# A change to a kernel

A Trainium2 kernel in Tile for eight cores. Each change is traced through the code before it is run; then its result is given, and at the end why.

## The inputs

From the reference program:

~~~python
kernel_name = 'mk_cond_resid_d2_seqx_r2_06663a'
~~~

The reference program's inputs, by name, type and shape, before any split over the cores:

~~~text
x: bfloat16 [32, 128, 512]
cond_2048: bfloat16 [32, 1024]
L0_cond_q_weight: bfloat16 [512, 512]
L0_cond_k_weight: bfloat16 [512, 512]
L0_cond_v_weight: bfloat16 [512, 512]
L0_cond_w_weight: bfloat16 [512, 512]
L0_cond_u_weight: bfloat16 [512, 512]
L1_cond_W_in: bfloat16 [2048, 512]
L1_cond_W_conv: bfloat16 [1024, 1, 4]
L1_cond_b_conv: bfloat16 [1024]
L1_cond_ln_g: bfloat16 [1024]
L1_cond_ln_b: bfloat16 [1024]
L1_cond_W_xproj: bfloat16 [48, 1024]
L1_cond_W_dt: bfloat16 [16, 16]
L1_cond_b_dt: bfloat16 [16]
L1_cond_A_log: bfloat16 [16]
L1_cond_D: bfloat16 [1024]
L1_cond_W_out: bfloat16 [512, 1024]
~~~

## The kernel

This version passes the check below.

~~~python
from concourse import mybir, bass
from concourse.dve_ops import TENSOR_ADD_SAT
dt = mybir.dt
ALU = mybir.AluOpType
AF = mybir.ActivationFunctionType
AX = mybir.AxisListType
BF, F32, F16, I32 = dt.bfloat16, dt.float32, dt.float16, dt.int32
ET = mybir.EngineType
P = 128
B = 4
T = 128
NTOK = B * T
CH = 16
NCH = T // CH
TL = 32
NM = T // TL
NT = TL * B
def input_shard_spec():
    d8 = ("core_a", "core_b", "hbm")
    return {"x": (d8, None, None), "cond_2048": (d8, None)}
def kernel(tc, ins, outs):
    nc = tc.nc
    out = outs[0]
    sb_cm = tc.sbuf_pool(name="sb", bufs=1)
    ps_cm = tc.psum_pool(name="ps", bufs=1)
    with sb_cm as sb, ps_cm as ps, nc.allow_low_precision(reason="0/1 masks, max rounded to bf16"):
        cur = [sb]
        def S(shape, d, name, tag=None, bufs=1):
            return cur[0].tile(shape, d, name=name, tag=tag or name, bufs=bufs)
        cnt = [0]
        ROT = ["mm", "w", "mm", "y", "mm", "w", "mm", "y"]
        NB = {"mm": 4, "w": 2, "y": 2}
        def PS(shape, d=F32, tag=None):
            if tag is None:
                tag = ROT[cnt[0] % 8]
                cnt[0] += 1
            return ps.tile(shape, d, name="ps_" + tag, tag=tag, bufs=NB[tag])
        mm = nc.tensor.matmul
        V, G, A = nc.vector, nc.gpsimd, nc.scalar
        ms = tc.manual_schedule(engines={ET.PE, ET.Activation, ET.DVE, ET.Pool})
        ms.__enter__()
        A.preload_act_table_set("natural_log_exp_and_others")
        cnd = S([P, 1024], BF, "cnd")
        WT = {"w": S([P, 4, 512], BF, "WTw")}
        WinT = S([P, 4, 2048], BF, "WinT")
        WxT = S([P, 8, 48], BF, "WxT")
        WoT = S([P, 8, 512], BF, "WoT")
        vecr = S([P, P], BF, "vecr")
        wxdt = S([16, 1024], BF, "wxdt")
        wcn = S([8, 512], BF, "wcn")
        outT = S([P, 4, T, B], BF, "outT")
        tu2 = S([P, 4, T, B], BF, "tu2")
        V.memset(vecr[:], 0.0)
        l0 = tc.sbuf_pool(name="l0", bufs=1)
        lp = l0.__enter__()
        x_sb = lp.tile([P, B, 512], BF, name="x_sb")
        cn4 = lp.tile([B, 1024], BF, name="cn4")
        nc.sync.dma_start(out=cn4[:], in_=ins["cond_2048"][:, :])
        nc.sync.dma_start(out=x_sb[:], in_=ins["x"].rearrange("b t h -> t b h"))
        for k in ("q", "k", "v", "u", "w"):
            if k != "w":
                WT[k] = lp.tile([P, 4, 512], BF, name="WT" + k)
            nc.sync.dma_start_transpose(out=WT[k][:], in_=ins[f"L0_cond_{k}_weight"][:, :])
        for i, k in enumerate(("ln_g", "ln_b", "D", "b_conv")):
            nc.sync.dma_start(out=vecr[8 * i:8 * i + 8, :], in_=ins["L1_cond_" + k].rearrange("(j p) -> j p", p=P))
        nc.sync.dma_start(out=vecr[32:33, 0:16], in_=ins["L1_cond_A_log"].rearrange("(a d) -> a d", a=1))
        nc.sync.dma_start(out=vecr[33:34, 0:16], in_=ins["L1_cond_b_dt"].rearrange("(a d) -> a d", a=1))
        nc.sync.dma_start(out=vecr[64:80, 0:16], in_=ins["L1_cond_W_dt"][:, :])
        nc.sync.dma_start(out=wxdt[:], in_=ins["L1_cond_W_xproj"][32:48, :])
        nc.sync.dma_start(out=wcn[:], in_=ins["L1_cond_W_conv"].rearrange("(j p) o k -> j (p o k)", p=P))
        nc.sync.dma_start_transpose(out=WinT[:], in_=ins["L1_cond_W_in"][:, :])
        nc.sync.dma_start_transpose(out=WxT[:], in_=ins["L1_cond_W_xproj"][:, :])
        nc.sync.dma_start_transpose(out=WoT[:], in_=ins["L1_cond_W_out"][:, :])
        onesf = S([P, P], F32, "onesf")
        V.memset(onesf[:], 1.0)
        V.memset(cnd[:], 0.0)
        identf = S([P, P], F32, "identf")
        G.affine_select(out=identf[:], in_=onesf[:], pattern=[[-1, P]], base=0, channel_multiplier=1,
                        compare_op=ALU.is_equal, fill=0.0)
        ident = S([P, P], BF, "ident")
        V.tensor_copy(ident[:], identf[:])
        V.tensor_copy(cnd[0:B, :], cn4[:])
        onesm = S([P, P], BF, "onesm")
        V.memset(onesm[:], 1.0 / 1024)
        m8 = S([P, 2, 4], BF, "m8")
        tmask = S([P, CH], F32, "tmask")
        pair = S([P, 2, 64], F32, "pair")
        selc = S([P, 4], BF, "selc")
        sel = S([P, 4, P], BF, "sel")
        rep = S([16, 8, 16], BF, "rep")
        m32 = S([P, 32], F32, "m32")
        one1 = S([1, 1], F32, "one1")
        V.memset(one1[:], 1.0)
        bias2 = S([P, 1024], BF, "bias2")
        G.memset(bias2[:], 0.0)
        hot = S([P, B], BF, "hot")
        phalf = S([P, 2], F32, "phalf")
        V.memset(phalf[:], 0.5)
        negm = []
        for b in range(B):
            n = S([P, 4, 32], BF, f"negm{b}")
            V.memset(n[:], 0.0)
            negm.append(n)
        V.tensor_reduce(selc[:], identf[:].rearrange("p (j r) -> p r j", j=4)[:, 0:4, :], axis=AX.X, op=ALU.add)
        V.tensor_reduce(m8[:], identf[:].rearrange("p (b h d) -> p h b d", b=4, h=2), axis=AX.X, op=ALU.add)
        V.tensor_reduce(tmask[:], identf[:].rearrange("p (h t b) -> p t h b", h=2, b=4), axis=AX.XY, op=ALU.add)
        for h in range(2):
            V.tensor_reduce(pair[:, h, :], identf[:].rearrange("p (h n) -> p n h", h=2), axis=AX.X, op=ALU.add)
        V.tensor_reduce(m32[:], identf[:].rearrange("p (b n) -> p n b", b=4), axis=AX.X, op=ALU.add)
        G.tensor_copy(sel[:], selc[:].unsqueeze(2).to_broadcast([P, 4, P]))
        V.tensor_tensor(hot[:], ident[:, 0:B], ident[:, 4:5].to_broadcast([P, B]), op=ALU.add)
        G.tensor_copy(rep[:], ident[0:16, 0:16].unsqueeze(1).to_broadcast([16, 8, 16]))
        cur[0] = lp
        xn0T = S([P, 4, B, T], BF, "xn0T")
        xT = S([P, 4, T, B], BF, "xT")
        mv0 = S([P, B, 2], F32, "mv0")
        sq = {}
        pcT = PS([P, 8, B])
        for j in range(8):
            mm(pcT[:, j, :], cnd[:, 128 * j:128 * j + 128], ident[:, 0:B], start=True, stop=True)
        s2 = S([P, 8, B], BF, "s2")
        A.activation(s2[:], pcT[:], AF.Square)
        cTa = sb.tile([P, 8, B], F32, name="cTa")
        A.copy(cTa[:], pcT[:])
        xs = []
        cbs = []
        for b in range(B):
            pc = PS([P, 512])
            mm(pc[:], ident[:, b:b + 1].to_broadcast([P, P]), cnd[:, 0:512], start=True, stop=True)
            cb = S([P, 512], BF, "cb", bufs=4)
            A.copy(cb[:], pc[:])
            cbs.append(cb)
        st0 = []
        for b in range(B):
            x_ = S([P, 512], BF, f"xs{b}")
            (V if b < 2 else G).tensor_tensor(x_[:], x_sb[:, b, :], cbs[b][:], op=ALU.mult)
            xs.append(x_)
            st0.append(S([P, 6], F32, "st0", bufs=4))
            if b > 0:
                V.bn_stats(st0[b - 1][:], xs[b - 1][:])
        V.bn_stats(st0[3][:], xs[3][:])
        for b in range(B):
            V.bn_aggr(mv0[:, b, :], st0[b][:])
        ve0 = S([P, B], F32, "ve0")
        V.tensor_scalar_add(ve0[:], mv0[:, :, 1], 1e-5)
        def square(k, e):
            g_ = k in ("u", "w")
            sq[k] = S([P, 4, 512], BF, "sq" + k, tag="sqg" if g_ else "sqw", bufs=2 if g_ else 3)
            if e is A:
                A.activation(sq[k][:], WT[k][:], AF.Square)
            else:
                e.tensor_tensor(sq[k][:], WT[k][:], WT[k][:], op=ALU.mult)
        for b in range(B):
            pt = PS([P, 4, P], BF)
            for j in range(4):
                nc.tensor.transpose(pt[:, j, :], x_sb[:, b, 128 * j:128 * j + 128], ident[:])
            A.copy(xT[:, :, :, b], pt[:])
        ln0 = S([P, B], F32, "ln0")
        A.activation(ln0[:], ve0[:], AF.Ln)
        rs0 = S([P, B], F32, "rs0")
        A.activation(rs0[:], ln0[:], AF.Exp, scale=-0.5)
        def warm(n, cols=512):
            p = PS([P, 512])
            for _ in range(n):
                mm(p[:, 0:cols], ident[:], cnd[:, 0:cols], start=True, stop=True)
        warm(8)
        xn0s = []
        for b in range(B):
            xn0 = S([P, 512], BF, "xn0", bufs=4)
            V.tensor_scalar(xn0[:], xs[b][:], mv0[:, b, 0:1], rs0[:, b:b + 1], op0=ALU.subtract, op1=ALU.mult)
            xn0s.append(xn0)
        for b in range(B):
            pt = PS([P, 4, P], BF)
            for j in range(4):
                nc.tensor.transpose(pt[:, j, :], xn0s[b][:, 128 * j:128 * j + 128], ident[:])
            if b % 2 == 1:
                A.copy(xn0T[:, :, b, :], pt[:])
            else:
                V.tensor_copy(xn0T[:, :, b, :], pt[:])
        square("q", V)
        square("k", V)
        square("v", A)
        square("u", G)
        square("w", G)
        dcs = {}
        def dcoef_mm(ks):
            pd = PS([P, len(ks), 4, B])
            for i, k in enumerate(ks):
                o0 = 0 if k in ("q", "k", "v") else 4
                for ob in range(4):
                    for j in range(4):
                        mm(pd[:, i, ob, :], sq[k][:, j, 128 * ob:128 * ob + 128], s2[:, o0 + j, :], start=(j == 0), stop=(j == 3))
            return pd
        def dcoef_ev(ks, nm, pd):
            n = len(ks)
            de = S([P, n, 4, B], F32, "de" + nm)
            V.tensor_scalar_add(de[:], pd[:], 1e-8)
            dl = S([P, n, 4, B], F32, "dl" + nm)
            A.activation(dl[:], de[:], AF.Ln)
            dd = sb.tile([P, n, 4, B], F32, name="dd" + nm)
            A.activation(dd[:], dl[:], AF.Exp, scale=-0.5)
            for i, k in enumerate(ks):
                dcs[k] = dd[:, i]
        qT = S([P, 4, B, T], BF, "qT")
        kT = S([P, 4, B, T], BF, "kT")
        vsT = S([P, 4, T, B], BF, "vsT")
        vaug = S([P, B, 16, 33], BF, "vaug")
        G.memset(vaug[:, :, :, 32:33], 1.0)
        dqk = S([P, 4, B], F32, "dqk")
        sv = S([P, 4, B], F32, "sv")
        def proj(k, ob):
            p = PS([P, B, T])
            for j in range(4):
                mm(p[:], WT[k][:, j, 128 * ob:128 * ob + 128], xn0T[:, j, :, :], start=(j == 0), stop=(j == 3))
            return p
        def lprep():
            cur[0] = sb
            pv = PS([P, P], BF)
            nc.tensor.transpose(pv[:], vecr[:], ident[:])
            vecb = S([P, 80], BF, "vecb")
            A.copy(vecb[:], pv[:, 0:80])
            pwc = PS([P, 4, 8], BF)
            for k in range(4):
                nc.tensor.transpose(pwc[:, k, :], wcn[:, :].rearrange("j (p k) -> j k p", k=4)[:, k, :], ident[0:8, 0:8])
            wconv = S([P, 4, 8], BF, "wconv")
            A.copy(wconv[:], pwc[:])
            pab = PS([P, 2])
            mm(pab[:], rep[:].rearrange("p a b -> p (a b)"), vecb[0:16, 32:34], start=True, stop=True)
            ab = S([P, 2], F32, "ab")
            A.copy(ab[:], pab[:])
            dcv = S([P, 8, 4, P], BF, "dcv")
            for j in range(8):
                G.tensor_tensor(dcv[:, j, :, :], ident[:].unsqueeze(1).to_broadcast([P, 4, P]),
                                wconv[:, :, j].unsqueeze(2).to_broadcast([P, 4, P]), op=ALU.mult)
            dgm = S([P, 8, P], BF, "dgm")
            G.tensor_tensor(dgm[:], ident[:].unsqueeze(1).to_broadcast([P, 8, P]),
                            vecb[:, 0:8].unsqueeze(2).to_broadcast([P, 8, P]), op=ALU.mult)
            cur[0] = lp
            return vecb, wconv, ab, dcv, dgm
        def bprep():
            swt = S([P, 8], F32, "swt")
            V.tensor_reduce(swt[:], wconv[:].rearrange("p k j -> p j k"), axis=AX.X, op=ALU.add)
            bt2 = S([P, 8, 5], BF, "bt2")
            V.tensor_tensor(bt2[:, :, 0:4], cTa[:], swt[:].unsqueeze(2).to_broadcast([P, 8, B]), op=ALU.mult)
            V.tensor_copy(bt2[:, :, 4], vecb[:, 24:32])
            return bt2
        def bprep2():
            pb2 = PS([P, 1024], BF)
            for j in range(8):
                nc.tensor.transpose(pb2[0:5, 128 * j:128 * j + 128], bt2[:, j, :], ident[:])
            A.copy(bias2[0:5, :], pb2[0:5, :])
        for ob in range(4):
            pk_ = proj("k", ob)
            pq_ = proj("q", ob)
            if ob == 0:
                pd = dcoef_mm(("q", "k"))
                dcoef_ev(("q", "k"), "qk", pd)
                V.scalar_tensor_tensor(dqk[:], dcs["q"], 32.0 ** -0.5, dcs["k"], op0=ALU.mult, op1=ALU.mult)
            if ob == 2:
                pd = dcoef_mm(("v",))
                dcoef_ev(("v",), "v", pd)
                V.tensor_tensor(sv[:], dcs["v"], cTa[:, 4:8, :], op=ALU.mult)
            A.copy(kT[:, ob, :, :], pk_[:])
            V.tensor_tensor(qT[:, ob, :, :], pq_[:], dqk[:, ob, :].unsqueeze(2).to_broadcast([P, B, T]), op=ALU.mult)
            if ob == 1:
                vecb, wconv, ab, dcv, dgm = lprep()
                bt2 = bprep()
            if ob == 2:
                dcoef_ev(("u", "w"), "uw", dcoef_mm(("u", "w")))
        def smax(b):
            ps4 = [PS([P, 4, P]) for _ in range(4)]
            for i in range(4):
                for j in range(4):
                    r = slice(32 * j, 32 * j + 32)
                    mm(ps4[j][:, i, :], qT[r, i, b, :], kT[r, i, b, :], start=True, stop=True)
            return ps4
        def smred(b, ps4, js=range(4)):
            for j in js:
                V.tensor_reduce(negm[b][:, j, 0:4], ps4[j][:], axis=AX.X, op=ALU.max, negate=True)
        nmTs = {}
        def nmt(b):
            pn = PS([P, P], BF)
            nc.tensor.transpose(pn[:], negm[b][:].rearrange("p j r -> p (j r)"), ident[:])
            nmT = S([P, P], BF, "nmT", bufs=2)
            V.tensor_copy(nmT[:], pn[:])
            nmTs[b] = nmT
        def vproj(ob):
            p = proj("v", ob)
            for b in range(B):
                A.activation(vsT[:, ob, :, b], p[:, b, :], AF.Copy, scale=sv[:, ob, b:b + 1])
        smred(0, smax(0))
        vproj(0)
        vproj(1)
        smred(1, smax(1))
        vproj(2)
        nmt(0)
        sm2 = smax(2)
        vproj(3)
        smred(2, sm2, (0, 1))
        nmt(1)
        smred(2, sm2, (2, 3))
        cur[0] = sb
        bbc = S([P, 512], BF, "bbc")
        dbc = S([P, 512], BF, "dbc")
        for tl, k in ((bbc, "ln_b"), (dbc, "D")):
            for h in range(2):
                nc.sync.dma_start(out=tl[64 * h:64 * h + 64, :],
                                  in_=ins["L1_cond_" + k].rearrange("(h f) -> h f", h=2)[h:h + 1, :].to_broadcast([64, 512]))
        wr = S([P, 8, 3, 16], BF, "wr")
        wg = S([P, 8, 3, 16], BF, "wg")
        wg4 = S([P, 8, 3, P], BF, "wg4")
        def wprep():
            pw = PS([P, 8, 16])
            for j in range(8):
                mm(pw[:, j, :], wxdt[:, 128 * j:128 * j + 128], vecb[0:16, 64:80], start=True, stop=True)
            G.tensor_copy(wr[:, :, 0:2, :].rearrange("p a q d -> p a (q d)"), WxT[:, :, 0:32])
            A.copy(wr[:, :, 2, :], pw[:])
            G.tensor_tensor(wg[:].rearrange("p a q d -> p a (q d)"), wr[:].rearrange("p a q d -> p a (q d)"),
                            vecb[:, 0:8].unsqueeze(2).to_broadcast([P, 8, 48]), op=ALU.mult)
            G.tensor_copy(wg4[:].rearrange("p a q (r d) -> p (a q) r d", d=16),
                          wg[:].rearrange("p a q d -> p (a q) d").unsqueeze(2).to_broadcast([P, 24, 8, 16]))
        cst = S([P, 4], F32, "cst")
        acol = S([P, 1], F32, "acol")
        def cprep():
            pk = PS([P, 3, 32])
            for j in range(8):
                mm(pk[:].rearrange("p q (h d) -> p q h d", h=2), vecb[:, 8 + j:9 + j].to_broadcast([P, P]), wr[:, j, :, :].unsqueeze(2).to_broadcast([P, 3, 2, 16]), start=(j == 0), stop=(j == 7))
            pkm = S([P, 3, 32], F32, "pkm")
            V.tensor_tensor(pkm[:], pk[:], m32[:].unsqueeze(1).to_broadcast([P, 3, 32]), op=ALU.mult)
            V.tensor_reduce(cst[:, 0:3], pkm[:], axis=AX.X, op=ALU.add)
            V.tensor_tensor(cst[:, 3:4], cst[:, 2:3], ab[:, 1:2], op=ALU.add)
        wprep()
        cur[0] = lp
        def vtr(b):
            pt = PS([P, 16, 32], BF)
            for ob in range(4):
                nc.tensor.transpose(pt[:, 4 * ob:4 * ob + 4, :].rearrange("p a d -> p (a d)"), vsT[:, ob, :, b], ident[:])
            V.tensor_copy(vaug[:, b, :, 0:32], pt[:])
        def upart(ob):
            p = PS([P, T, B])
            for j in range(4):
                mm(p[:], WT["u"][:, j, 128 * ob:128 * ob + 128], vsT[:, j, :, :], start=(j == 0), stop=(j == 3))
            tv = S([P, T, B], BF, "tv", bufs=2)
            V.tensor_tensor(tv[:], p[:], dcs["u"][:, ob, :].unsqueeze(1).to_broadcast([P, T, B]), op=ALU.mult)
            G.tensor_tensor(tu2[:, ob, :, :], tv[:], xT[:, ob, :, :], op=ALU.add)
        def attn(b):
            nmT = nmTs[b]
            ps4 = [PS([P, 4, P]) for _ in range(4)]
            for i in range(4):
                for j in range(4):
                    r = slice(32 * j, 32 * j + 32)
                    mm(ps4[j][:, i, :], sel[r, i, :], nmT[r, :], start=True, stop=False)
                for j in range(4):
                    r = slice(32 * j, 32 * j + 32)
                    mm(ps4[j][:, i, :], kT[r, i, b, :], qT[r, i, b, :], start=False, stop=True)
            pts = []
            for j in range(4):
                pT = S([P, 4, P], BF, "pT", bufs=8)
                A.activation(pT[:], ps4[j][:], AF.Exp)
                pts.append(pT)
            return pts
        aos = {}
        def av(b, pts):
            pos = [PS([P, 8, 33]), PS([P, 8, 33])]
            for j in range(4):
                for i in range(4):
                    h = 4 * i + j
                    mm(pos[h // 8][:, h % 8, :], pts[j][:, i, :], vaug[:, b, h, :], start=True, stop=True)
            ao = S([P, 16, 32], BF, "ao", bufs=2)
            rd = S([P, 16], F32, "rd", bufs=2)
            for hh in range(2):
                V.reciprocal(rd[:, 8 * hh:8 * hh + 8], pos[hh][:, :, 32])
            for hh in range(2):
                V.tensor_tensor(ao[:, 8 * hh:8 * hh + 8, :], pos[hh][:, :, 0:32],
                                rd[:, 8 * hh:8 * hh + 8].unsqueeze(2).to_broadcast([P, 8, 32]), op=ALU.mult)
            aos[b] = ao
        def aot(b):
            ao = aos[b]
            pt = PS([P, 4, P], BF)
            for ob in range(4):
                nc.tensor.transpose(pt[:, ob, :], ao[:, 4 * ob:4 * ob + 4, :].rearrange("p a d -> p (a d)"), ident[:])
            A.copy(outT[:, :, :, b], pt[:])
        pts = {0: attn(0)}
        upart(0)
        pts[1] = attn(1)
        vtr(0)
        vtr(1)
        nmt(2)
        smred(3, smax(3))
        av(0, pts[0])
        upart(1)
        pts[2] = attn(2)
        nmt(3)
        av(1, pts[1])
        aot(0)
        vtr(2)
        vtr(3)
        upart(2)
        pts[3] = attn(3)
        av(2, pts[2])
        aot(1)
        aot(2)
        av(3, pts[3])
        upart(3)
        aot(3)
        A.preload_act_table_set("silu_and_others")
        bprep2()
        cur[0] = sb
        cprep()
        cur[0] = lp
        dcw = dcs["w"]
        l0.__exit__(None, None, None)
        l1 = tc.sbuf_pool(name="l1", bufs=1, reuse_waits="tile")
        cur[0] = l1.__enter__()
        A.activation(acol[:], ab[:, 0:1], AF.Tanh)
        G.tensor_scalar_mul(acol[:], acol[:], -0.01)
        x1T = S([P, 4, T, B], BF, "x1T")
        xr = S([P, 8, 3 + T, B], BF, "xr")
        for t in range(3):
            A.mul(xr[:, :, t, :], cTa[:], -1.0)
        zer = S([P, TL], F32, "zer")
        G.memset(zer[:], 0.0)
        Pc = S([P, T], F32, "Pc")
        bnd = S([P, 2, T], F32, "bnd")
        xcs = {}
        data = {}
        def rsq(e, v, y, t):
            e.tensor_scalar(y.bitcast(I32), v.bitcast(I32), -0.5, 1597463007.0, op0=ALU.mult, op1=ALU.add)
            yield
            for _ in range(2):
                if e is V:
                    V.scalar_tensor_tensor(t, y, -0.5, y, op0=ALU.mult, op1=ALU.mult)
                    yield
                    V.tensor_tensor(t, t, v, op=ALU.mult)
                    yield
                    V.scalar_tensor_tensor(y, t, 1.5, y, op0=ALU.add, op1=ALU.mult)
                    yield
                else:
                    e.tensor_tensor(t, y, y, op=ALU.mult)
                    e.tensor_tensor(t, t, v, op=ALU.mult)
                    e.tensor_scalar(t, t, -0.5, 1.5, op0=ALU.mult, op1=ALU.add)
                    e.tensor_tensor(y, y, t, op=ALU.mult)
        def front_a(m, split=False):
            E1 = V if m == 0 else G
            ts = slice(TL * m, TL * m + TL)
            p = PS([P, 4, TL, B], tag="mm")
            n = 0
            for ob in range(4):
                for j in range(4):
                    mm(p[:, ob, :, :], WT["w"][:, j, 128 * ob:128 * ob + 128], outT[:, j, ts, :], start=(j == 0), stop=(j == 3))
                    n += 1
                    if n % 6 == 0:
                        yield 600
            yield 400
            if m == 0:
                warm(6)
            tw = S([P, 4, TL, B], BF, "tw", bufs=1)
            V.tensor_tensor(tw[:], p[:], dcw.unsqueeze(2).to_broadcast([P, 4, TL, B]), op=ALU.mult)
            E1.tensor_tensor(x1T[:, :, ts, :], tw[:], tu2[:, :, ts, :], op=ALU.add)
            yield 3
            for gq in range(2):
                p = PS([P, 4, TL, B], tag="mm")
                n = 0
                for jj in range(4):
                    j = 4 * gq + jj
                    for i in range(4):
                        mm(p[:, jj, :, :], WinT[:, i, 128 * j:128 * j + 128], x1T[:, i, ts, :], start=(i == 0), stop=(i == 3))
                    n += 4
                    if jj in (0, 2):
                        yield 400 * (1 + jj // 2)
                if split:
                    yield 0
                A.copy(xr[:, 4 * gq:4 * gq + 4, 3 + TL * m:3 + TL * m + TL, :], p[:])
                yield 400
            yield 1
            xc = S([P, 8, TL, B], BF, "xc", bufs=2)
            xcs[m] = xc
            for gq in range(2):
                p = PS([P, 4, TL, B], tag="mm")
                n = 0
                for jj in range(4):
                    j = 4 * gq + jj
                    for k in range(4):
                        mm(p[:, jj, :, :], dcv[:, j, k, :], xr[:, j, TL * m + k:TL * m + k + TL, :], start=(k == 0), stop=False)
                    mm(p[:, jj, :, :], bias2[:, 128 * j:128 * j + 128], hot[:].unsqueeze(1).to_broadcast([P, TL, B]), start=False, stop=True)
                    n += 5
                    if jj in (0, 2):
                        yield 500 * (1 + jj // 2)
                if split:
                    yield 0
                A.activation(xc[:, 4 * gq:4 * gq + 4, :, :], p[:], AF.Silu)
                yield 500
        def head(m, px, tb2, rs, X2, XD, ss):
            ts = slice(TL * m, TL * m + TL)
            V.scalar_tensor_tensor(X2[:, 0, :], px[0][:], rs[:, 32:33], bbc[:], op0=ALU.mult, op1=ALU.add)
            th = S([P, TL], F32, "th", bufs=2)
            A.activation(th[:], tb2[:, 2, :], AF.Tanh, bias=cst[:, 3:4])
            ad = S([P, TL], F32, "ad", bufs=2)
            V.tensor_scalar(ad[:], th[:], acol[:], 1.0, op0=ALU.mult, op1=ALU.add)
            junk = S([P, 512], BF, "junk", bufs=1)
            A.activation(junk[:], X2[:, 0, :], AF.Square, accum_out=ss[:, 0:1])
            yield 0
            V.tensor_tensor_scan(Pc[:, ts], ad[:], zer[:], 1.0, op0=ALU.mult, op1=ALU.add)
            iP = S([P, TL], F32, "iP", bufs=2)
            V.reciprocal(iP[:], Pc[:, ts])
            bdT = S([P, TL], BF, "bdT", bufs=2)
            V.scalar_tensor_tensor(bdT[:], tb2[:, 0, :], cst[:, 0:1], iP[:], op0=ALU.add, op1=ALU.mult)
            bdx = S([P, 2, 2, CH, B], BF, "bdx", bufs=2)
            nv = S([P, 2], F32, "nv", bufs=2)
            nrm = S([P, 2], F32, "nrm", bufs=2)
            cTt = S([P, TL], BF, "cTt", bufs=2)
            Cm = S([P, TL, 2, 4], BF, "Cm", bufs=2)
            data[m] = (X2, XD, bdx, Cm, nrm)
            def bd(c):
                for h in range(2):
                    V.tensor_tensor(bdx[:, c, h], bdT[:, CH * c:CH * c + CH].unsqueeze(2).to_broadcast([P, CH, B]),
                                    m8[:, h, :].unsqueeze(1).to_broadcast([P, CH, B]), op=ALU.mult)
            def norm(c):
                pss = PS([P, 1], tag="mm")
                mm(pss[:], pair[:].rearrange("p h n -> p (h n)"), ss[:, c:c + 1], start=True, stop=True)
                V.tensor_scalar_min(nv[:, c:c + 1], pss[:], 1.0)
                G.tensor_tensor(nrm[:, c:c + 1], nv[:, c:c + 1], phalf[:, c:c + 1], op=ALU.pow)
            norm(0)
            bd(0)
            yield 0
            A.mul(bnd[:, 0, ts], iP[:], 10.0)
            A.mul(bnd[:, 1, ts], iP[:], -10.0)
            yield 0
            V.scalar_tensor_tensor(cTt[:], tb2[:, 1, :], cst[:, 1:2], Pc[:, ts], op0=ALU.add, op1=ALU.mult)
            G.tensor_tensor(XD[:, 0, :], X2[:, 0, :], dbc[:], op=ALU.mult)
            G.tensor_tensor(Cm[:].rearrange("p t a b -> p t (a b)"), cTt[:].unsqueeze(2).to_broadcast([P, TL, 8]),
                            m8[:].rearrange("p a b -> p (a b)").unsqueeze(1).to_broadcast([P, TL, 8]), op=ALU.mult)
            yield 0
            bd(1)
            V.scalar_tensor_tensor(X2[:, 1, :], px[1][:], rs[:, 33:34], bbc[:], op0=ALU.mult, op1=ALU.add)
            A.activation(junk[:], X2[:, 1, :], AF.Square, accum_out=ss[:, 1:2])
            yield 0
            norm(1)
            G.tensor_tensor(XD[:, 1, :], X2[:, 1, :], dbc[:], op=ALU.mult)
        def front_b(m):
            first = m == 0
            E1 = V if first else G
            ts = slice(TL * m, TL * m + TL)
            xc = xcs[m]
            p = PS([P, TL, B], tag="mm")
            for j in range(8):
                mm(p[:], onesm[:], xc[:, j, :, :], start=(j == 0), stop=(j == 7))
            mu = S([P, NT], BF, "mu", bufs=2)
            A.copy(mu[:], p[:].rearrange("p t b -> p (t b)"))
            yield 800
            xcc = S([P, 8, TL, B], BF, "xcc", bufs=2)
            xsq = S([P, 8, TL, B], BF, "xsq", bufs=2)
            for hh in range(2):
                js = slice(4 * hh, 4 * hh + 4)
                E1.tensor_tensor(xcc[:, js].rearrange("p a t b -> p a (t b)"), xc[:, js].rearrange("p a t b -> p a (t b)"),
                                 mu[:].unsqueeze(1).to_broadcast([P, 4, NT]), op=ALU.subtract)
            yield 2
            A.activation(xsq[:, 0:4], xcc[:, 0:4], AF.Square)
            yield 1
            if first:
                V.tensor_tensor(xsq[:, 4:8], xcc[:, 4:8], xcc[:, 4:8], op=ALU.mult)
            else:
                A.activation(xsq[:, 4:8], xcc[:, 4:8], AF.Square)
            yield 1
            pT4 = PS([P, 3, TL, B], tag="mm")
            def pj(q):
                for j in range(8):
                    mm(pT4[:, q], wg4[:, j, q, :], xcc[:, j, :, :], start=(j == 0), stop=(j == 7))
            pj(0)
            yield 800
            pvr = PS([P, TL, B], tag="mm")
            for j in range(8):
                mm(pvr[:], onesm[:], xsq[:, j, :, :], start=(j == 0), stop=(j == 7))
            vv = S([P, 34], F32, "vv", bufs=2)
            rs = S([P, 34], F32, "rs", bufs=2)
            tn = S([P, 34], F32, "tn", bufs=2)
            vrow = S([1, NT], F32, "vrow", bufs=2)
            A.copy(vrow[:], pvr[0:1].rearrange("p t b -> p (t b)"))
            for b in range(B):
                r = slice(32 * b, 32 * b + 32)
                if first:
                    V.tensor_scalar_add(vv[r, 0:32], pvr[r, :, b], 1e-5)
                else:
                    A.copy(vv[r, 0:32], pvr[r, :, b])
            yield 800
            prow = PS([P, 2], tag="mm")
            for c in range(2):
                for h in range(2):
                    mm(prow[64 * h:64 * h + 64, c:c + 1], vrow[:, 64 * c:64 * c + 64], one1[:], start=True, stop=True)
            pj(1)
            if first:
                ra = rsq(V, vv[:, 0:32], rs[:, 0:32], tn[:, 0:32])
                rb = rsq(V, vv[:, 32:34], rs[:, 32:34], tn[:, 32:34])
                next(ra)
                next(ra)
                V.tensor_scalar_add(vv[:, 32:34], prow[:], 1e-5)
                for _ in rb:
                    next(ra, None)
            else:
                A.copy(vv[:, 32:34], prow[:])
                E1.tensor_scalar_add(vv[:], vv[:], 1e-5)
                for _ in rsq(E1, vv[:], rs[:], tn[:]):
                    pass
            yield 800
            pj(2)
            yield 800
            tB = S([P, 3, TL], F32, "tB", bufs=2)
            for b in range(B):
                r = slice(32 * b, 32 * b + 32)
                A.copy(tB[r, :, :], pT4[r, 0:3, :, b])
            X2 = S([P, 2, 512], BF, "X2", bufs=2)
            XD = S([P, 2, 512], BF, "XD", bufs=2)
            ss = S([P, 2], F32, "ss", bufs=2)
            px = []
            for c in range(2):
                p = PS([P, 512], tag="mm")
                px.append(p)
                for h in range(2):
                    for j in range(4):
                        mm(p[64 * h:64 * h + 64, 128 * j:128 * j + 128],
                           xcc[:, 4 * h + j, CH * c:CH * c + CH, :].rearrange("p t b -> p (t b)"), dgm[:, 4 * h + j, :], start=True, stop=True)
                if c == 0:
                    tb2 = S([P, 3, TL], F32, "tb2", bufs=2)
                    E1.tensor_tensor(tb2[:], tB[:], rs[:, 0:32].unsqueeze(1).to_broadcast([P, 3, TL]), op=ALU.mult)
                yield 800
            yield 1
            if first:
                yield from head(m, px, tb2, rs, X2, XD, ss)
                return
            for c in range(2):
                if first:
                    V.scalar_tensor_tensor(X2[:, c, :], px[c][:], rs[:, 32 + c:33 + c], bbc[:], op0=ALU.mult, op1=ALU.add)
                else:
                    xa = S([P, 512], BF, "xa", bufs=2)
                    A.activation(xa[:], px[c][:], AF.Copy, scale=rs[:, 32 + c:33 + c])
                    G.tensor_tensor(X2[:, c, :], xa[:], bbc[:], op=ALU.add)
                if c == 0:
                    th = S([P, TL], F32, "th", bufs=2)
                    A.activation(th[:], tb2[:, 2, :], AF.Tanh, bias=cst[:, 3:4])
                    ad = S([P, TL], F32, "ad", bufs=2)
                    E1.tensor_scalar(ad[:], th[:], acol[:], 1.0, op0=ALU.mult, op1=ALU.add)
                yield 0
            yield 1
            for c in range(2):
                junk = S([P, 512], BF, "junk", bufs=1)
                A.activation(junk[:], X2[:, c, :], AF.Square, accum_out=ss[:, c:c + 1])
            V.tensor_tensor_scan(Pc[:, ts], ad[:], zer[:], 1.0 if first else Pc[:, TL * m - 1:TL * m], op0=ALU.mult, op1=ALU.add)
            yield 0
            iP = S([P, TL], F32, "iP", bufs=2)
            V.reciprocal(iP[:], Pc[:, ts])
            yield 0
            A.mul(bnd[:, 0, ts], iP[:], 10.0)
            A.mul(bnd[:, 1, ts], iP[:], -10.0)
            bdT = S([P, TL], BF, "bdT", bufs=2)
            V.scalar_tensor_tensor(bdT[:], tb2[:, 0, :], cst[:, 0:1], iP[:], op0=ALU.add, op1=ALU.mult)
            bdx = S([P, 2, 2, CH, B], BF, "bdx", bufs=2)
            for h in range(2):
                E1.tensor_tensor(bdx[:, :, h, :, :], bdT[:].rearrange("p (c t) -> p c t", c=2).unsqueeze(3).to_broadcast([P, 2, CH, B]),
                                 m8[:, h, :].unsqueeze(1).unsqueeze(1).to_broadcast([P, 2, CH, B]), op=ALU.mult)
            yield 0
            pss = PS([P, 2], tag="mm")
            mm(pss[:], pair[:].rearrange("p h n -> p (h n)"), ss[:], start=True, stop=True)
            nv = S([P, 2], F32, "nv", bufs=2)
            V.tensor_scalar_min(nv[:], pss[:], 1.0)
            nrm = S([P, 2], F32, "nrm", bufs=2)
            G.tensor_tensor(nrm[:], nv[:], phalf[:], op=ALU.pow)
            yield 0
            cTt = S([P, TL], BF, "cTt", bufs=2)
            V.scalar_tensor_tensor(cTt[:], tb2[:, 1, :], cst[:, 1:2], Pc[:, ts], op0=ALU.add, op1=ALU.mult)
            Cm = S([P, TL, 2, 4], BF, "Cm", bufs=2)
            G.tensor_tensor(Cm[:].rearrange("p t a b -> p t (a b)"), cTt[:].unsqueeze(2).to_broadcast([P, TL, 8]),
                            m8[:].rearrange("p a b -> p (a b)").unsqueeze(1).to_broadcast([P, TL, 8]), op=ALU.mult)
            for c in range(2):
                G.tensor_tensor(XD[:, c, :], X2[:, c, :], dbc[:], op=ALU.mult)
            data[m] = (X2, XD, bdx, Cm, nrm)
        sgs = {}
        def gate(m):
            sg = S([P, 8, TL, B], BF, "sg", bufs=2)
            sgs[m] = sg
            ts = slice(TL * m, TL * m + TL)
            for gq in range(2):
                p = PS([P, 4, TL, B], tag="mm")
                for jj in range(4):
                    j = 4 * gq + jj
                    for i in range(4):
                        mm(p[:, jj, :, :], WinT[:, i, 1024 + 128 * j:1024 + 128 * j + 128], x1T[:, i, ts, :], start=(i == 0), stop=(i == 3))
                    yield 400
                A.activation(sg[:, 4 * gq:4 * gq + 4], p[:], AF.Silu)
        y2s = {}
        def gating(c, py, last):
            m, ci = c // 2, c % 2
            if ci == 0:
                y2s[m] = S([P, 8, TL, B], BF, "y2T", bufs=2)
            y2 = y2s[m]
            tl = slice(CH * ci, CH * ci + CH)
            if last:
                for h in range(2):
                    V.tensor_tensor(y2[:, 4 * h:4 * h + 4, tl, :], py[:, :, :, h, :], sgs[m][:, 4 * h:4 * h + 4, tl, :], op=ALU.mult)
            else:
                ys = S([P, 4, CH, 2, B], BF, "ys", bufs=2)
                A.copy(ys[:], py[:])
                for h in range(2):
                    G.tensor_tensor(y2[:, 4 * h:4 * h + 4, tl, :], ys[:, :, :, h, :], sgs[m][:, 4 * h:4 * h + 4, tl, :], op=ALU.mult)
        def gather(ob, rec, dsts, engs):
            with tc.collective(replica_groups=[list(range(8))], shared_outs=[rec[:]], sems=1) as cc:
                (rsem,) = cc.sems
                n = cc.remote_dma_broadcast_einops(rec[:], ob[:], remote_sem=rsem, repeat="R p f -> S p R f")
                cc.wait_inc(rsem, n, acquire=[rec[:]])
            for (dst, src), e in zip(dsts, engs):
                e.dma_start(out=dst, in_=src)
        def outp(m):
            ts = slice(TL * m, TL * m + TL)
            y2 = y2s[m]
            p = PS([P, 512], tag="mm")
            for j in range(4):
                mm(p[:, 128 * j:128 * j + 128], x1T[:, j, ts, :].rearrange("p t b -> p (t b)"), ident[:],
                   start=(j == 0), stop=False, skip_group_check=True)
            yield 400
            for j in range(8):
                mm(p[:], y2[:, j, :, :].rearrange("p t b -> p (t b)"), WoT[:, j, :], start=False, stop=(j == 7), skip_group_check=True)
                if j % 2 == 1:
                    yield 800
            ob = S([P, 512], BF, "ob", bufs=2)
            A.copy(ob[:], p[:])
            rec = S([P, 8, 512], BF, "rec", bufs=2)
            gather(ob, rec, [(out[b:b + 29:4, ts, :].rearrange("r t f -> t r f"), rec[b:b + 125:4]) for b in range(B)],
                   [nc.sync] * 4)
            yield 0
        def outh(c):
            m, ci = c // 2, c % 2
            ts = slice(CH * c, CH * c + CH)
            tl = slice(CH * ci, CH * ci + CH)
            y2 = y2s[m]
            p = PS([64, 512], tag="mm")
            for j in range(4):
                mm(p[:, 128 * j:128 * j + 128], x1T[:, j, ts, :].rearrange("p t b -> p (t b)"), ident[:],
                   start=(j == 0), stop=False, skip_group_check=True)
            yield 400
            for j in range(8):
                mm(p[:], y2[:, j, tl, :].rearrange("p t b -> p (t b)"), WoT[:, j, :],
                   start=False, stop=(j == 7), skip_group_check=True)
                yield 700
            ob = S([64, 512], BF, "obh", bufs=2)
            A.copy(ob[:], p[:])
            rec = S([64, 8, 512], BF, "rech", bufs=2)
            gather(ob, rec, [(out[b:b + 29:4, ts, :].rearrange("r t f -> t r f"), rec[b:b + 61:4]) for b in range(B)],
                   [nc.sync, nc.scalar if c == NCH - 1 else nc.sync] * 2)
            yield 0
        gs = {-1: S([P, 512], F16, "g", bufs=6)}
        G.memset(gs[-1][:], 0.0)
        jk = S([P, 1], F32, "jk")
        LHs, plrs, ws, pys = {}, {}, {}, {}
        LA = 6
        def lh(tt):
            c, t = tt // CH, tt % CH
            X2, XD, bdx, Cm, nrm = data[c // 2]
            if t == 0:
                plr = PS([P, P], tag="mm")
                mm(plr[:], bdx[:, c % 2].rearrange("p h t b -> p (h t b)"), ident[:], start=True, stop=True)
                pl = S([P, P], BF, "plr", bufs=2)
                A.activation(pl[:], plr[:], AF.Copy, scale=nrm[:, c % 2:c % 2 + 1])
                plrs[c] = pl
            if t % 4 == 0:
                LHs[tt // 4] = S([P, 4, P], BF, "LH", bufs=4)
            A.activation(LHs[tt // 4][:, t % 4, :], plrs[c][:], AF.Copy, scale=tmask[:, t:t + 1])
        def wmm(tt, warm=False):
            c = tt // CH
            w = PS([P, 512], tag="w")
            if warm:
                mm(w[:, 0:320], ident[:], data[c // 2][0][:, c % 2, 0:320], start=True, stop=True)
            mm(w[:], LHs[tt // 4][:, tt % 4, :], data[c // 2][0][:, c % 2, :], start=True, stop=True)
            ws[tt] = w
        def ymm(tt):
            c, t = tt // CH, tt % CH
            Cm = data[c // 2][3]
            py = pys[c]
            for q in range(4):
                mm(py[:, q, t, :, :], gs[tt][:, 128 * q:128 * q + 128],
                   Cm[:, tt % TL, :, :], start=False, stop=(t == CH - 1), skip_group_check=True)
        def pyinit(c):
            X2, XD, bdx, Cm, nrm = data[c // 2]
            py = PS([P, 4, CH, 2, B], tag="y")
            for h in range(2):
                for q in range(4):
                    mm(py[:, q, :, h, :], XD[:, c % 2, 128 * q:128 * q + 128],
                       ident[:, 64 * h:64 * h + 64].rearrange("p (t b) -> p t b", b=B),
                       start=(h == 0 and q == 0), stop=False, skip_group_check=True)
            pys[c] = py
        def chain(*gens):
            for gq in gens:
                yield from gq
        class Bg:
            def __init__(self, gen):
                self.g, self.wait, self.done, self.cost = gen, 0, False, 0
            def step(self):
                try:
                    v = next(self.g)
                    self.wait, self.cost = v % 100, v // 100
                except StopIteration:
                    self.done = True
            def drain(self):
                while not self.done:
                    self.step()
        Bg(front_a(0)).drain()
        fb, fa = Bg(front_b(0)), Bg(front_a(1, True))
        def run(g, n):
            for _ in range(n):
                g.step()
        run(fb, 1)
        run(fa, 3)
        run(fb, 4)
        run(fa, 1)
        run(fb, 6)
        run(fb, 1)
        run(fb, 1)
        run(fa, 4)
        run(fa, 3)
        run(fb, 1)
        lh(0)
        run(fa, 2)
        run(fb, 1)
        run(fa, 2)
        lh(1)
        lh(2)
        wmm(0)
        early = {0: lambda: (lh(3), run(fa, 1), run(fb, 1)), 1: lambda: (lh(4), run(fa, 2), run(fb, 1)),
                 2: lambda: (lh(5), run(fa, 2), run(fb, 1)), 3: lambda: (fa.drain(), fb.drain())}
        credit = 0
        ter = []
        idle = False
        for tt in range(T):
            m, c, t = tt // TL, tt // CH, tt % CH
            st = tt % TL
            if st == 0:
                if m > 0:
                    pri.drain()
                    ter.append(Bg(outp(m - 1)))
                pri = Bg(front_b(m + 1) if m + 1 < NM else iter(()))
                sec = Bg(chain(*([front_a(m + 2)] if m + 2 < NM else []), gate(m)))
                gated = False
            if st == TL - LA:
                pri.drain()
            if tt + LA < T and tt > 3:
                lh(tt + LA)
            if tt + 1 < T:
                wmm(tt + 1, warm=idle)
            if tt > 0:
                ymm(tt - 1)
            if t == 0:
                pyinit(c)
            w = ws[tt]
            V.tensor_copy(jk[:], w[:, 0:1])
            gs[tt] = S([P, 512], F16, "g", bufs=6)
            V.custom_op(TENSOR_ADD_SAT, out=gs[tt][:], in0=gs[tt - 1][:], in1=w[:], s0=bnd[:, 0, tt:tt + 1], s1=bnd[:, 1, tt:tt + 1])
            if st == 0 and m > 0:
                gating(c - 1, pys[c - 1], False)
            credit = min(credit + 7, 10)
            idle = True
            if tt in early:
                early[tt]()
                if tt == 3:
                    for k in range(4):
                        lh(LA + k)
                continue
            if pri.wait > 0:
                pri.wait -= 1
            elif not pri.done:
                pri.step()
                credit -= pri.cost
                idle = idle and pri.cost == 0
            if sec.wait > 0:
                sec.wait -= 1
            else:
                while credit > 0 and not sec.done and sec.wait == 0:
                    sec.step()
                    credit -= sec.cost
                    idle = False
            if st > 3:
                while credit > 0 and ter:
                    ter[0].step()
                    credit -= ter[0].cost
                    idle = False
                    if ter[0].done:
                        ter.pop(0)
            if not gated and (st == TL - 2 or (sec.done and st > CH)):
                sec.drain()
                gating(c - 1, pys[c - 1], False)
                gated = True
                if m == NM - 1:
                    ter.append(Bg(outh(NCH - 2)))
        while ter:
            ter.pop(0).drain()
        fin = Bg(outh(NCH - 1))
        fin.step()
        pw_ = PS([P, 512], tag="mm")
        for _ in range(4):
            mm(pw_[:], ident[:], data[NM - 1][0][:, 1, :], start=True, stop=True)
        ymm(T - 1)
        gating(NCH - 1, pys[NCH - 1], True)
        fin.drain()
        l1.__exit__(None, None, None)
        ms.__exit__(None, None, None)
~~~

## The check

Each version is built for the chip and then run in the instruction-level simulator with its race detector on. The run must end, and the outputs must be finite and agree with the reference within bounds. A version can fail by a data race, a semaphore race, a deadlock, NaN or inf, wrong values, a read of memory that it has not written, or a refusal by the build. The simulator fills memory that was never written with NaN and refuses most reads of bytes that still belong to an earlier tile. Tile gives a tile its slot at its first write; tiles of one tag take their slots in the order in which the code first writes them, while other ready work may be reordered; a deadlock over slots is found when the kernel is built. The race detector takes semaphore waits and drains, with what follows from them, as order. Queue order serves between TensorE's matmuls and transposes, except in the row-tile case below; on another engine it does not order a compute instruction's write after an earlier compute instruction's read, whatever the distance. It also counts as data races, when nothing orders them, two engines on one PSUM bank and 32-partition quadrant, reads included; two matmuls from different row tiles of one tiling mode into one bank and quadrant; and two Pool instructions in which different Q7 cores both read or both write the same 16 partitions, the cores being counted from each operand's start partition. A wait on an engine's compute instruction covers its earlier compute instructions. Most reads of SBUF or PSUM bytes last written under another tensor's name are refused, padding included.

## Change 1, to the kernel above

~~~diff
--- before.py
+++ after.py
@@ -267,16 +267,15 @@
                 bt2 = bprep()
             if ob == 2:
                 dcoef_ev(("u", "w"), "uw", dcoef_mm(("u", "w")))
-        def smax(b):
-            ps4 = [PS([P, 4, P]) for _ in range(4)]
+        def smax(b, jp):
+            js = (2 * jp, 2 * jp + 1)
+            pb = [PS([P, 4, P]) for _ in js]
             for i in range(4):
-                for j in range(4):
+                for p, j in zip(pb, js):
                     r = slice(32 * j, 32 * j + 32)
-                    mm(ps4[j][:, i, :], qT[r, i, b, :], kT[r, i, b, :], start=True, stop=True)
-            return ps4
-        def smred(b, ps4, js=range(4)):
-            for j in js:
-                V.tensor_reduce(negm[b][:, j, 0:4], ps4[j][:], axis=AX.X, op=ALU.max, negate=True)
+                    mm(p[:, i, :], qT[r, i, b, :], kT[r, i, b, :], start=True, stop=True)
+            for p, j in zip(pb, js):
+                V.tensor_reduce(negm[b][:, j, 0:4], p[:], axis=AX.X, op=ALU.max, negate=True)
         nmTs = {}
         def nmt(b):
             pn = PS([P, P], BF)
@@ -288,17 +287,18 @@
             p = proj("v", ob)
             for b in range(B):
                 A.activation(vsT[:, ob, :, b], p[:, b, :], AF.Copy, scale=sv[:, ob, b:b + 1])
-        smred(0, smax(0))
+        smax(0, 0)
+        smax(0, 1)
         vproj(0)
+        smax(1, 0)
         vproj(1)
-        smred(1, smax(1))
+        smax(1, 1)
         vproj(2)
         nmt(0)
-        sm2 = smax(2)
+        smax(2, 0)
         vproj(3)
-        smred(2, sm2, (0, 1))
         nmt(1)
-        smred(2, sm2, (2, 3))
+        smax(2, 1)
         cur[0] = sb
         bbc = S([P, 512], BF, "bbc")
         dbc = S([P, 512], BF, "dbc")
@@ -343,22 +343,21 @@
             tv = S([P, T, B], BF, "tv", bufs=2)
             V.tensor_tensor(tv[:], p[:], dcs["u"][:, ob, :].unsqueeze(1).to_broadcast([P, T, B]), op=ALU.mult)
             G.tensor_tensor(tu2[:, ob, :, :], tv[:], xT[:, ob, :, :], op=ALU.add)
-        def attn(b):
+        pts = {b: [None] * 4 for b in range(B)}
+        def attn(b, jp):
             nmT = nmTs[b]
-            ps4 = [PS([P, 4, P]) for _ in range(4)]
+            js = (2 * jp, 2 * jp + 1)
+            pb = [PS([P, 4, P]) for _ in js]
             for i in range(4):
-                for j in range(4):
+                for p, j in zip(pb, js):
                     r = slice(32 * j, 32 * j + 32)
-                    mm(ps4[j][:, i, :], sel[r, i, :], nmT[r, :], start=True, stop=False)
-                for j in range(4):
+                    mm(p[:, i, :], sel[r, i, :], nmT[r, :], start=True, stop=False)
+                for p, j in zip(pb, js):
                     r = slice(32 * j, 32 * j + 32)
-                    mm(ps4[j][:, i, :], kT[r, i, b, :], qT[r, i, b, :], start=False, stop=True)
-            pts = []
-            for j in range(4):
-                pT = S([P, 4, P], BF, "pT", bufs=8)
-                A.activation(pT[:], ps4[j][:], AF.Exp)
-                pts.append(pT)
-            return pts
+                    mm(p[:, i, :], kT[r, i, b, :], qT[r, i, b, :], start=False, stop=True)
+            for p, j in zip(pb, js):
+                pts[b][j] = S([P, 4, P], BF, "pT", bufs=8)
+                A.activation(pts[b][j][:], p[:], AF.Exp)
         aos = {}
         def av(b, pts):
             pos = [PS([P, 8, 33]), PS([P, 8, 33])]
@@ -380,28 +379,33 @@
             for ob in range(4):
                 nc.tensor.transpose(pt[:, ob, :], ao[:, 4 * ob:4 * ob + 4, :].rearrange("p a d -> p (a d)"), ident[:])
             A.copy(outT[:, :, :, b], pt[:])
-        pts = {0: attn(0)}
+        attn(0, 0)
+        attn(0, 1)
+        smax(3, 0)
+        vtr(0)
+        attn(1, 0)
+        smax(3, 1)
         upart(0)
-        pts[1] = attn(1)
-        vtr(0)
+        attn(1, 1)
+        nmt(2)
         vtr(1)
-        nmt(2)
-        smred(3, smax(3))
         av(0, pts[0])
+        attn(2, 0)
+        nmt(3)
         upart(1)
-        pts[2] = attn(2)
-        nmt(3)
+        attn(2, 1)
         av(1, pts[1])
         aot(0)
         vtr(2)
+        attn(3, 0)
+        upart(2)
+        attn(3, 1)
         vtr(3)
-        upart(2)
-        pts[3] = attn(3)
         av(2, pts[2])
         aot(1)
+        upart(3)
         aot(2)
         av(3, pts[3])
-        upart(3)
         aot(3)
         A.preload_act_table_set("silu_and_others")
         bprep2()
@@ -812,13 +816,12 @@
         run(fa, 1)
         run(fb, 6)
         run(fb, 1)
-        run(fb, 1)
         run(fa, 4)
         run(fa, 3)
         run(fb, 1)
         lh(0)
         run(fa, 2)
-        run(fb, 1)
+        run(fb, 2)
         run(fa, 2)
         lh(1)
         lh(2)
~~~

### Trace

1. The hunks in diff order.
   - `smax(b, jp)` replaces `smax`/`smred`: two PSUM tiles per call instead of four, with the two `V.tensor_reduce` into `negm[b]` inside it.
   - The call list spreads `smax(0..2, 0/1)` among `vproj` and `nmt`.
   - `attn(b, jp)` takes two PSUM tiles and stores `pT` tiles into a new dict `pts`.
   - The attention sequence is reordered: `smax(3, *)`, `nmt(2)`, `nmt(3)`, `vtr`, `upart`, `av`, `aot`.
   - In the scan prologue, one `run(fb, 1)` is dropped and a later one becomes `run(fb, 2)`.

2. Names. Do any callers of the old forms remain? `smred`, `sm2` and `pts = {0: attn(0)}` are all removed, and `smax(3)` becomes `smax(3, 0)` and `smax(3, 1)`. `pts[b][j] = S(...)` is a subscript store, so `attn` reads the outer dict defined on the line before it. `av(b, pts)` receives `pts[0]`, a list of four. Each list is filled by both `jp` calls before its `av`.

3. PSUM tags during attention. `ROT` is mm, w, mm, y repeated, with 4+2+2 buffers, which is eight 2 KiB banks. `PS([P, 4, P])` in fp32 is 4*128*4 = 2048 bytes, one bank. A pair takes two adjacent entries, (mm, w), (w, mm), (mm, y) or (y, mm), so never two of w or two of y. Could a write wait for a release that comes later in code? In the new `smax`, both reduces are issued before the function returns. In `attn`, both Exp reads are too. `vproj`, `vtr`, `upart`, `av`, `aot` and `nmt` also read all their tiles before returning. So every release precedes, in code order, the next function's first write, and at most two tiles are unread at once. No slot cycle can form; the old form, which held four across `vproj(3)`, was tighter.

4. Row tiles. `smax` with jp=0 writes pb[0] from partitions 0:32 and pb[1] from 32:64; jp=1 uses 64:96 and 96:128. The Trainium skill's PSUM page says that different row tiles must not write one bank at the same time. Each tile gets only one `j`: `for p, j in zip(pb, js)`. A later pair can reuse the bank from another row tile, but a V reduce or an A Exp reads the earlier tile first, and the new first write waits for that release. That reader waited for the last matmul of its own tile, so the order runs through the reader.

5. Accumulation in `attn`. For i=0: start on pb[0], start on pb[1], then accumulate on pb[0] and pb[1]. For i=1 a new start clears the bank's bits, while columns of i=0 are already complete. For i=3 the same. No group is open when another starts in that bank, since the accumulating loop over the pair ends before the next i.

6. Row-max data. Does `nmt(b)` come after both halves of `smax(b, *)`?
   - b=0: both `smax(0, *)` come before `vproj(0)`, and `nmt(0)` after `vproj(2)`.
   - b=1: `smax(1, 1)` precedes `vproj(2)`, and `nmt(1)` is later.
   - b=2: `smax(2, 1)` closes the first list; `nmt(2)` follows `attn(1, 1)`.
   - b=3: `smax(3, 1)` precedes `upart(0)`; `nmt(3)` follows `attn(2, 0)`.
   Columns 4:32 of `negm` still come from the memset.

7. `nmT` with bufs=2. `nmt(2)` needs the slot of `nmT` 0, last read in `attn(0, 1)`, which is earlier. `nmt(3)` needs that of 1, last read in `attn(1, 1)`, also earlier. `attn(2, 0)` comes after `nmt(2)`, and `attn(3, 0)` after `nmt(3)`.

8. `pT` with bufs=8. Batches 0 and 1 fill eight slots. `attn(2, 0)` writes the ninth and tenth; would it wait for a later `av`? `av(0, pts[0])` stands just above it and frees four. `attn(2, 1)` takes the other two. `attn(3, 0)` and `attn(3, 1)` need the slots of batch 1, and `av(1, pts[1])` is above both.

9. `ao` and `rd`, bufs=2. `av(2)` needs the slot of `ao` 0: `aot(0)` is earlier. `av(3)` needs that of 1: `aot(1)` is earlier. `vaug`: `vtr(0)` and `vtr(1)` precede `av(0)`; `vtr(2)` and `vtr(3)` precede `av(2)`. `upart(3)` moves up, but it reads only `vsT`, `xT` and `dcs["u"]`, all written before; `tv` with two buffers is drained by the Pool add in each call. `tu2` is complete before `front_a`.

10. The prologue: does `lh(0)` still find its data? Steps of `front_b(0)`: 1 `mu`, 2 `xcc`, 3 and 4 `xsq`, 5 `pj(0)`, 6 `pvr`, 7 `prow`, 8 `pj(2)`, 9 and 10 `px`, 11 `yield 1`, 12 `X2[:, 0]` and the square, 13 scan, `bdT`, `data[m]`, `norm(0)`, `bd(0)`, 14 `bnd`, 15 `cTt`, `XD` 0 and `Cm`, 16 `bd(1)` and `X2[:, 1]`, 17 the end. The new count is 1+4+6+1 = 12 before the `fa` runs, then one more, giving 13 at `lh(0)`. The old count was 14. `lh(0)` reads `data[0]`, `bdx[:, 0]` and `nrm[:, 0:1]`, all made in step 13: `data[m] = (X2, XD, bdx, Cm, nrm)`, `norm(0)`, `bd(0)`. It is the last step that suffices, and it has run.

11. After `run(fb, 2)` the count is 15, the same as the old 14+1. `bnd` (step 14) precedes the first `TENSOR_ADD_SAT`, and `XD` 0 and `Cm` (step 15) precede `pyinit(0)`. The `early` entries then continue from the same positions.

12. The mm tag in the prologue. After step 12, `px[0]` has had its read and `px[1]` stays unread until step 16. `fa` stands at 4, then goes to 8 (gq=0 written and copied), then 11 (gq=1 written, copy pending at the split). Step 13 opens `pss`, read at once by `V.tensor_scalar_min`. `lh(0)` opens `plr`, read at once by A. Unread at the peak: `px[1]`, gq=1 and one of these, three of four. Step 12 of `fa` copies gq=1. No first write needs a later release.

13. Engine neighbours of the moved step 13. It now follows `fa` steps 5 to 11, which use PE and A for `WinT`, `x1T` and `xr`; none reads anything from step 13. PE's `pss` needs `ss[:, 0:1]` from A in step 12, which is earlier. No cross wait appears.

14. Weighing. All moved reads have their writers ahead in code order, live counts stay within each tag, and tile sizes and operand kinds are unchanged. The riskiest new access is `lh(0)` reading `nrm` and `bdx` with one step less of `fb`, closed by `data[m] = (X2, XD, bdx, Cm, nrm)` and `norm(0)`/`bd(0)` in step 13. Next is the ninth `pT`, closed by `av(0, pts[0])` above `attn(2, 0)`. The forecast is a pass.

Verdict before the run: it passes the check (chance of passing: 94 in 100).

### Result

The version passed the check.

## Why change 1 passed

A near version read memory that it had not written, or went out of bounds:

~~~text
concourse.bass_interp.WorkerFailure: Worker process crashed during simulation: 1 (exit code 1), 2 (exit code 1), 3 (exit code 1), 4 (exit code 1), 5 (exit code 1), 6 (exit code 1), 7 (exit code 1), 8 (exit code 1)
Worker 1 raised RuntimeError: Attempt to read data for sbuf tensor XD_1285 (id: 151) accessed memory that's potentially conflicting with
- xn0_280 (line 29, id: 64)
(The other workers' errors are in this exception's `raised`, and on stderr.)
~~~

From that version to this one:

~~~diff
--- before.py
+++ after.py
@@ -822,5 +822,5 @@
         lh(0)
         run(fa, 2)
-        run(fb, 1)
+        run(fb, 2)
         run(fa, 2)
         lh(1)
~~~

The easiest place to break was the count of `fb` steps before the scan loop. Tile takes dependencies from the order of the code, so a read of a tile must come after the line that first writes it; the message and the code decide this.

`head` writes `XD[:, 0, :]` only in step 15 of `front_b(0)`. In the loop's first trip `pyinit(0)`, the only reader of `XD`, comes before `early[0]()` steps `fb` again. So 15 steps are needed by then. This version makes 1+4+6+1 = 12, then 1 before `lh(0)`, then `run(fb, 2)`: 15. The passing kernel before it had 14 plus `run(fb, 1)`.

The near version has `run(fb, 1)` there: 14. `pyinit(0)` then reads an `XD` not yet written, whose bytes were last written under `xn0`, a tile of the closed `l0` pool. The message names that pair, `XD_1285` and `xn0_280`; the reading instruction is the matmul in `pyinit`, as no other line reads `XD`. `bnd` is ready at step 14, and `Cm`, made in step 15, is first read by `ymm(0)` at `tt` = 1, after `early[0]`, so neither would fail there.

The PSUM pairs hold because every function called in the two reordered lists reads its tiles before it returns.

On a chip. No chip run of this version is shown, and a pass in the simulator leaves that open.

The trace in hindsight. The forecast was right, and step 11 decided it: a count of 15 puts `XD` and `Cm` ahead of `pyinit(0)`. Recounted and true: 17 steps of `front_b(0)`, 13 at `lh(0)`, 15 after `run(fb, 2)`, `fa` at 4, 8 and 11, three of four mm slots, and the eight `pT` slots.

Two statements are false. Step 10: "It is the last step that suffices"; step 13 is the first that suffices. Step 9: `upart(3)` does not read "only" `vsT`, `xT` and `dcs["u"]`; it also reads `WT["u"]`, loaded near the start of the kernel, so the conclusion stands. Step 14's ranking of `lh(0)` as the riskiest new access is a judgement rather than a false statement, but the near version fails on `XD` in `pyinit(0)`, where 14 steps are one short, while its `lh(0)` still has its 13.

The pass settles the slot and PSUM doubts of steps 3, 4, 8 and 12 for the checker. No step rested on left-out lines.

To carry over. When calls that advance a generator are moved or merged, recount its steps up to each first read of what it writes, including reads in functions called later in the same trip.
